# A change to a kernel

A Trainium2 kernel in raw Bass. Each change is traced through the code before it is run; then its result is given, and at the end why.

## The inputs

From the reference program:

~~~python
kernel_name = 'mk_seq_postln_d4_jaxref_r8_6b11e8'
~~~

The reference program's inputs, by name, type and shape:

~~~text
L0_attn_x: float32 [4, 512, 128]
L0_attn_time_decay: float32 [128, 1]
L0_attn_time_first: float32 [128, 1]
L0_attn_time_mix: float32 [1, 1, 128]
L0_attn_Wk: float32 [128, 128]
L0_attn_Wv: float32 [128, 128]
L0_attn_Wr: float32 [128, 128]
L0_attn_Wo: float32 [128, 128]
L0_ffn_W: float32 [8, 128, 128]
L0_ffn_b: float32 [8, 128]
L0_ffn_logits: float32 [8]
L0_ffn_u: float32 [8]
L1_attn_Wq: float32 [8, 8]
L1_attn_Wk: float32 [8, 8]
L1_attn_Wv: float32 [8, 8]
L1_attn_W_out: float32 [128, 128]
L1_attn_b_out: float32 [128]
L1_ffn_gate_w: float32 [8, 128]
L1_ffn_gate_b: float32 [8]
L1_ffn_w1: float32 [8, 128, 176]
L1_ffn_b1: float32 [8, 176]
L1_ffn_w3: float32 [8, 128, 176]
L1_ffn_b3: float32 [8, 176]
L1_ffn_w2: float32 [8, 176, 128]
L1_ffn_b2: float32 [8, 128]
L1_ffn_sw1: float32 [128, 176]
L1_ffn_sb1: float32 [176]
L1_ffn_sw3: float32 [128, 176]
L1_ffn_sb3: float32 [176]
L1_ffn_sw2: float32 [176, 128]
L1_ffn_sb2: float32 [128]
L2_attn_wq: float32 [128, 128]
L2_attn_wk: float32 [128, 128]
L2_attn_wv: float32 [128, 128]
L2_attn_wo: float32 [128, 128]
L2_ffn_ln1_w: float32 [128]
L2_ffn_ln2_w: float32 [128]
L2_ffn_wqkv: float32 [192, 128]
L2_ffn_wo: float32 [128, 128]
L2_ffn_gate_w: float32 [8, 128]
L2_ffn_w13: float32 [8, 512, 128]
L2_ffn_w2: float32 [8, 128, 256]
L3_attn_Wq: float32 [128, 128]
L3_attn_bq: float32 [128]
L3_attn_Wk: float32 [128, 32]
L3_attn_bk: float32 [32]
L3_attn_Wv: float32 [128, 32]
L3_attn_bv: float32 [32]
L3_attn_Wo: float32 [128, 128]
L3_attn_bo: float32 [128]
L3_attn_slopes: float32 [16]
L3_ffn_ln1_g: float32 [128]
L3_ffn_ln1_b: float32 [128]
L3_ffn_w1: float32 [512, 128]
L3_ffn_b1: float32 [512]
L3_ffn_ln2_g: float32 [512]
L3_ffn_ln2_b: float32 [512]
L3_ffn_w2: float32 [128, 512]
L3_ffn_b2: float32 [128]
~~~

## The kernel

This version passes the check below. Parts that the changes do not touch are left out, as marked.

~~~python
from contextlib import ExitStack
import numpy as np
import concourse.bass as bass
from concourse import mybir
F32 = mybir.dt.float32
BF16 = mybir.dt.bfloat16
ALU = mybir.AluOpType
ACT = mybir.ActivationFunctionType
AX_X = mybir.AxisListType.X
AX_XY = mybir.AxisListType.XY
P = 128
NB = 4
T = 512
NT = T // P
H = 16
HD = P // H
GH = 4
NG = H // GH
PARTS = 3
STACK = HD * PARTS * PARTS
ALIBI = 2 * PARTS
ROWS_SHIFT = P - PARTS
VW = 32
E = 8
NGATE = 9
MASKED = -1.0e30
FLT_MAX = 3.0e38
LN_EPS = 1e-5
(L0_MIX, L0_LINEAR, L1_ATTN, L1_MOE, L2_ATTN, L2_GQA, L2_MOE, L3_ATTN, L3_FFN) = range(9)
LAST = L3_FFN
NORMS = {L0_MIX: ("ln",), L0_LINEAR: ("ln",), L1_ATTN: ("ln",), L1_MOE: ("ln",), L2_ATTN: ("ln", "rms"),
         L2_GQA: ("rms",), L2_MOE: ("ln",), L3_ATTN: ("ln", "ln"), L3_FFN: ("ln",)}
# ... lines 33 to 39 stand in the diff
    dict(phase=L2_ATTN, kv=H, scale=HD ** -0.5, causal=True, rope=0, alibi=False),
    dict(phase=L2_GQA, kv=NG, scale=HD ** -0.5, causal=True, rope=1, alibi=False),
    dict(phase=L3_ATTN, kv=NG, scale=1.0, causal=True, rope=None, alibi=True),
]
PREP_USES = [5 if c["rope"] is not None else 3 for c in LAYERS]
PREP_BASE = [sum(NB * n for n in PREP_USES[:i]) for i in range(4)]
CHAINS = [(0,), (1, 2), (3,)]
_WHOLE = [(t, [j]) for t in range(NT) for j in range(GH)]
_CAUSAL = [(t, [j]) for t in range(2) for j in range(GH)] + [(2, [0, 1]), (2, [2, 3]), (3, [0, 1, 2, 3])]
ST_ITEMS = [_CAUSAL if c["causal"] else _WHOLE for c in LAYERS]
S_ITEMS = [[(NT - 1 - t, js) for t, js in _CAUSAL] if c["causal"] else _WHOLE for c in LAYERS]
NI = [len(x) for x in S_ITEMS]
ITEM_BASE = [sum(NB * NG * n for n in NI[:i]) for i in range(4)]
S_ORDER = [[0, 1, 5] * 5 + [1] if n == 16 else ([0, 1, 5] * 4)[:n] for n in NI]
def s_back(L, i):
# ... lines 55 to 63 left out
    before = chain[at - 1] if at else None
    after = chain[at + 1] if at + 1 < len(chain) else None
    is_first, is_last = isinstance(b, int) and b == 0, isinstance(b, int) and b == NB - 1
    last_block = None if is_first and before is None else (before, NB - 1) if is_first else (L, b - 1)
    next_block = None if is_last and after is None else (after, 0) if is_last else (L, b + 1)
    prev = (L, b, g - 1) if g else last_block and (*last_block, NG - 1)
    follow = (L, b, g + 1) if g < NG - 1 else next_block and (*next_block, 0)
    ahead = (L, b, g + 2) if g < 2 else next_block and (*next_block, g - 2)
    return prev, follow, ahead, next_block if g == 0 else None, last_block
NORM_BESIDE, LINEAR_SUM_BESIDE, LINEAR_NORM_BESIDE = 0, 5, 7
XT_BESIDE, LINEAR_BESIDE, LINEAR_XT_BESIDE = 3, 4, 11
SHIFT_BESIDE = {0: 7, 1: 4, 3: 4}
AFTER = {L1_MOE: 1, L2_MOE: 3}
PE_START = {L1_MOE: {0: 0, 1: 1, 2: 2, 3: 3, 4: 4}, L2_MOE: {0: 0, 1: 1, 2: 2}}
DVE_START = {L1_MOE: {0: 0, 1: 1, 2: 2, 3: 3}, L2_MOE: {3: 2}}
ACT_START = {L1_MOE: {4: ["v"], 6: ["q0"], 7: ["q1"], 8: ["k0"], 9: ["k1"]}, L2_MOE: {1: ["q"], 2: ["k"], 6: ["q1"], 8: ["k1"]}}
PE_PREP = {True: {0: 0, 2: 1, 4: 2, 6: 3, 8: 4}, False: {0: 0, 2: 1, 4: 2}}
DVE_PREP = {True: {0: 0, 2: 1, 4: 2, 6: 3}, False: {5: 2}}
ACT_PREP = {True: {0: ["xts"], 4: ["q0"], 6: ["q1"], 8: ["v", "k0"], 9: ["k1"]},
# ... lines 83 to 94 stand in the diff
BEFORE = {L1_MOE: 0, L2_MOE: 2}
MOE_CHUNKS = {L1_MOE: 13, L2_MOE: 16}
MOE_BASE = {L1_MOE: 0, L2_MOE: NB * 13}
W_COLS, _at = {}, 0
for _n, _w in [("l0_k", P), ("l0_v", P), ("l0_r", P), ("l0_o", P), ("l1_out", P),
               ("l2_q", P), ("l2_qs", P), ("l2_k", P), ("l2_ks", P), ("l2_v", P), ("l2_o", P),
               ("g_q", P), ("g_qs", P), ("g_k", 32), ("g_ks", 32), ("g_v", 32), ("g_o", P),
               ("l3_q", P), ("l3_k", 32), ("l3_v", 32), ("l3_o", P), ("l1_gate", E), ("l2_gate", E)]:
    W_COLS[_n] = (_at, _at + _w)
    _at += _w
W_TOTAL = _at
C_COLS, _at = {}, 0
for _n, _w in [("decay", 1), ("first", 1), ("mix", 1), ("ln1_w", 1), ("ln2_w", 1), ("bq", 1), ("bk", 1),
               ("f_ln1_g", 1), ("f_ln1_b", 1), ("f_ln2_g", 4), ("f_ln2_b", 4), ("m_b1", 13), ("m_b3", 13)]:
# ... lines 109 to 137 left out
def end_at(L, b):
    return EARLIER if is_last(b) and any(L == c[-1] for c in CHAINS) else LATER
def at_least(eng, sem, count):
    if isinstance(count, int) and count <= 0:
        return
    eng.wait_ge(sem, count)
def build(nc, d):
    ctx = ExitStack()
    with ctx:
        def sb(name, shape, dt=F32):
            return ctx.enter_context(nc.sbuf_tensor(name, shape, dt))
        def sem(name):
            return ctx.enter_context(nc.semaphore(name))
# ... lines 151 to 179 left out
        QS = sb("QS", [P, H, T], BF16)
        KS = sb("KS", [P, H, T], BF16)
        PQ = sb("PQ", [P, PARTS, T], BF16)
        PK = sb("PK", [P, PARTS, T], BF16)
        QF = sb("QF", [P, T])
        KF = sb("KF", [P, T])
        RA = sb("RA", [P, 2, T])
        SA = sb("RB", [P, 2, T + 1])
        RB = SA[:, :, 0:T]
        W0 = RA[:, :, :].rearrange("p a (n d) -> p (a n) d", d=P)
        VST = sb("VST", [P, NT, P])
        VA = sb("VA", [P, NT, H, VW])
        PT = [sb(f"PT{i}", [P, GH, T]) for i in range(2)]
        M = [sb(f"M{i}", [P, NT * GH]) for i in range(2)]
        MR = sb("MR", [P, NT * GH])
        MS = [sb(f"MS{i}", [P, NT, PARTS, GH], BF16) for i in range(2)]
# ... lines 196 to 204 stand in the diff
        slope_p = sb("slope_p", [H, PARTS], BF16)
        slope_w = sb("slope_w", [H, PARTS, T], BF16)
        YB = sb("YB", [P, NT, P])
        N1 = sb("N1", [P, NT, P])
        N2 = sb("N2", [P, NT, P])
        ST = sb("ST", [P, NT, 6])
        MV = sb("MV", [P, NT, 2])
        MS2 = sb("MS2", [P, NT])
        VE = sb("VE", [P, NT])
        RSTD = sb("RSTD", [P, NT])
        neg_half = sb("neg_half", [P, NT])
        bqs = sb("bqs", [P, 1])
        GL = sb("GL", [P, NB * NT, E])
        GE = sb("GE", [P, NB * NT, E])
# ... lines 219 to 222 left out
        GW = sb("GW", [P, NB * NT, NGATE])
# ... lines 224 to 243 left out
        qt0 = S1[0]
        LD_1 = 16 * (4 + 3 * H + 4)
        ld_c, ld_w0 = sem("load_first"), sem("load_l0_weights")
        ld_x, ld_0, ld_w, ld_1, ld_m1, ld_m2, ld_f = (sem("load_" + n) for n in
                                                      ("x", "l0", "weights", "l1", "moe1", "moe2", "ffn"))
        pool_const = sem("pool_const")
        pool_passed, pe_passed, dve_passed, sp_passed = sem("pool_passed"), sem("pe_passed"), sem("dve_passed"), sem("sp_passed")
        y_ready, y_added, var_ready, rstd_ready, normed, x_saved, xt_ready, xt_evac, out_done = (sem(n) for n in (
            "pe_y", "dve_y_added", "dve_var", "pool_rstd", "dve_normed", "pool_x_saved", "pe_xt", "act_xt", "dma_out"))
        z_sem, z2_sem, sel_ready, xm0_ready, xm_ready, kvr_ready, km_ready, ke_ready, rwkv_ready = (sem(n) for n in (
            "act_z", "dve_z", "dve_sel", "pool_xm0", "dve_xm", "pe_kvr", "dve_km", "act_ke", "dve_rwkv"))
        c0a, c0b, sg_ready = sem("act_cols0"), sem("dve_cols0"), sem("act_sigmoid")
        kv_ready, wkv_ready, gated = sem("dve_kv"), sem("dve_wkv"), sem("pool_gated")
        (proj_ready, prep_evac, parts_ready, parts_stored, v_placed, s_ready, max_done, m_split, mt_ready, m_evac,
         st_ready, exp_done, pv_done, o_evac, xts_ready, alibi_rows) = (sem(n) for n in (
# ... lines 259 to 266 stand in the diff
        stack_landed = [sem(f"dma_stack{g}") for g in range(NG)]
        shift_landed = [sem(f"dma_shift{i}") for i in range(2)]
        (lg_ready, gm_ready, ge_ready, gw_ready, gt_ready, gt_evac, rwb_ready, ab_ready, a_evac, u_ready, s1_ready,
         h_ready, yc_done) = (sem(n) for n in (
             "pe_logits", "dve_gmax", "act_gexp", "dve_gates", "pe_gates_t", "act_gates_t", "pool_rwb", "pe_ab", "act_a", "dve_u",
             "act_silu", "dve_h", "pe_chunk"))
        gates_placed, summed = sem("pool_gates"), sem("dve_summed")
        (qs_ready, qm_ready, fu_ready, fb_ready, fg_ready, fv_ready, fr_ready, fn_ready, ft_ready, ft_evac) = (sem(n) for n in (
            "dve_absum", "pe_absum", "pe_up", "dve_up", "act_gelu", "dve_fvar", "pool_frstd", "dve_fnorm", "pe_ft", "act_ft"))
# ... lines 276 to 282 stand in the diff
            return CC[0:rows, C_COLS[name][0] + i:C_COLS[name][0] + i + 1]
        def rc(name):
            return RC[:, R_COLS[name][0]:R_COLS[name][1]]
        def blk(t, b):
            return t[:, b * T:(b + 1) * T] if isinstance(b, int) else t[:, bass.ds(b * T, T)]
        def tiles(ap, n=NT):
            return ap.rearrange("p (a b) -> p a b", a=n)
        Y = bank[6]
        block = ctx.enter_context(nc.Block())
        NEXT_BIAS = {L0_MIX: lambda: BSEL[:, :], L0_LINEAR: lambda: rc("b_out"), L2_MOE: lambda: rc("bo"),
                     L3_ATTN: lambda: rc("f_b2")}
        def attn_weights(L):
            return [(WQKV1[:, 0, :], None, WQKV1[:, 1, :], None, WQKV1[:, 2, :], wc("l1_out")),
                    (wc("l2_q"), wc("l2_qs"), wc("l2_k"), wc("l2_ks"), wc("l2_v"), wc("l2_o")),
                    (wc("g_q"), wc("g_qs"), wc("g_k"), wc("g_ks"), wc("g_v"), wc("g_o")),
# ... lines 298 to 304 left out
        def item(L, b, g, i=0):
# ... lines 306 to 314 left out
        def xt_bank(p, b):
            here = p in (L1_ATTN, L2_ATTN, L2_GQA, L3_ATTN) and not (is_last(b) and p != L2_ATTN)
            return bank[6] if here else bank[7]
# ... lines 318 to 338 left out
        def _(sp):
# ... lines 340 to 354 left out
            for i, n in enumerate(("l1_wq", "l1_wk", "l1_wv")):
                for h in range(H):
                    sp.dma_start(WQKV1[h * HD:(h + 1) * HD, i, h * HD:(h + 1) * HD], d[n]).then_inc(ld_1, 16)
# ... lines 358 to 368 left out
            def store_parts(L, b):
                B = b + NB * L
                nk = LAYERS[L]["kv"] * HD
                for g in range(NG):
                    at_least(sp, stack_landed[g], B * 32)
                at_least(sp, parts_ready, B * 2 + 1)
                for j in range(PARTS):
                    sp.dma_start(bass.AP(tensor=scr_q, offset=j * T, ap=[[9 * T, P], [3 * T, 3], [1, T]]),
                                 PQ[:, :, :]).then_inc(parts_stored, 16)
                at_least(sp, parts_ready, B * 2 + 2)
                for i in range(PARTS):
                    sp.dma_start(bass.AP(tensor=scr_k, offset=3 * i * T, ap=[[9 * T, nk], [T, 3], [1, T]]),
                                 PK[0:nk, :, :]).then_inc(parts_stored, 16)
                at_least(sp, parts_stored, (B + 1) * 96)
            def load_stack(L, b, g):
# ... lines 384 to 388 left out
                sp.dma_start(QS[0:STACK, g * GH:(g + 1) * GH, :],
                             bass.AP(tensor=scr_q, offset=g * GH * STACK * T, ap=[[T, STACK], [STACK * T, GH], [1, T]])
                             ).then_inc(stack_landed[g], 16)
                n = GH if LAYERS[L]["kv"] == H else 1
                sp.dma_start(KS[0:STACK, g * n:(g + 1) * n, :],
                             bass.AP(tensor=scr_k, offset=g * n * STACK * T, ap=[[T, STACK], [STACK * T, n], [1, T]])
# ... lines 395 to 399 left out
                                 MSB[g % 2][i * GH:(i + 1) * GH, :]).then_inc(shift_landed[g % 2], 16)
            def passed(b):
                if not isinstance(b, int):
                    sp.sem_inc(sp_passed, 1)
            def store_o(L, b, g):
                sp.wait_ge(o_evac, U(L, b, g) + 1)
                passed(b)
                if g == 0:
                    at_least(sp, o_landed, (b + NB * L) * 32)
                    passed(b)
                sp.dma_start(bass.AP(tensor=scr_o, offset=g * P * T, ap=[[T, P], [1, T]]), OT[:, :]).then_inc(o_stored, 16)
            def load_o(L, b):
                B = b + NB * L
                sp.wait_ge(o_stored, (U(L, b, NG - 1) + 1) * 16)
# ... lines 414 to 432 stand in the diff
                    sp.wait_ge(st_ready, ITEM_BASE[L])
                    for i in range(PARTS):
                        for k in range(2):
                            r = STACK + 2 * i + k
                            sp.dma_start(QS[r:r + 1, :, :], slope_w[:, i, :]).then_inc(alibi_rows, 16)
                    sp.dma_start(KS[STACK:STACK + ALIBI, 0:NG, :], d["kpos"]).then_inc(alibi_rows, 16)
                if starts_chain(L):
                    store_parts(L, 0)
                    for g in range(3):
                        load_stack(L, 0, g)
                    load_shift(L, 0, 0)
                def unit(L, b, g):
                    prev, follow, ahead, prep, end = neighbours(L, b, g)
                    if g == 0:
                        load_stack(L, b, 3)
                    if g >= 2 and ahead:
                        load_stack(ahead[0], ahead[1], g - 1)
                    if prev:
                        store_o(*prev)
                    if follow:
                        load_shift(*follow)
                    if end and g == 0:
                        load_o(*end)
# ... lines 456 to 470 stand in the diff
            sp.dma_start(MW1[:, :], d["m2_w1"]).then_inc(ld_m2, 16)
            sp.dma_start(MW3[:, :], d["m2_w3"]).then_inc(ld_m2, 16)
            sp.dma_start(MW2[:, :, :], d["m2_w2"]).then_inc(ld_m2, 16)
            attention_sp(2)
            attention_sp(3)
            with sp.Fori(0, NB) as b:
                sp.wait_ge(normed, b + 4 * LAST + 1)
                sp.dma_start(d["out"][bass.ds(b, 1)].rearrange("a (t p) c -> p (a t) c", p=P), N1[:, :, :]).then_inc(out_done, 16)
            sp.wait_ge(out_done, 16 * NB)
        @block.gpsimd
        def _(pool):
            g = nc.gpsimd
            def wait(sem, count):
                at_least(pool, sem, count)
                if not isinstance(count, int):
                    pool.sem_inc(pool_passed, 1)
# ... lines 487 to 492 left out
            def shifted(b):
# ... lines 494 to 496 left out
                xs = XTP[:, b, 0:T] if isinstance(b, int) else XTP[:, bass.ds(b, 1), 0:T].rearrange("p a b -> p (a b)")
                g.tensor_tensor(XM0, xs, cols0[:, 0:1].to_broadcast([P, T]), ALU.mult).then_inc(xm0_ready, 1)
# ... lines 499 to 504 left out
            g.memset(VA[:, :, :, HD:HD + 1], 1.0)
            g.memset(RWT[:, :], 0.0).then_inc(pool_const, 1)
            pool.drain()
            def rstd(idx, eps):
                wait(var_ready, idx + 1)
                g.tensor_scalar(VE[:, :], MS2[:, :], eps, 1.0, ALU.add, ALU.mult)
                pool.drain()
                g.tensor_tensor(RSTD[:, :], VE[:, :], neg_half[:, :], ALU.pow).then_inc(rstd_ready, 1)
            def post_root(p, b):
                n0 = norm_index(p, b)
                if p == L2_GQA:
                    wait(var_ready, n0 + 1)
                    g.tensor_copy(blk(X1, b), YB[:, :, :].rearrange("p a b -> p (a b)")).then_inc(x_saved, 1)
                rstd(n0, LN_EPS)
            def post_save(p, b):
# ... lines 520 to 523 left out
                wait(normed, pi + 1) if len(NORMS[p]) == 1 else wait(var_ready, n0 + 2)
                if p in NEXT_BIAS:
                    if p == L0_MIX:
                        wait(sel_ready, 1)
# ... lines 528 to 537 left out
            def layer0_pool(b):
# ... lines 539 to 544 left out
                wait(wkv_ready, b + 1)
                wait(sg_ready, b + 1)
                g.tensor_tensor(KV, KV, SG, ALU.mult).then_inc(gated, 1)
# ... lines 548 to 551 left out
            def prep_pool(L, b):
                B = b + NB * L
# ... lines 554 to 556 left out
                nk = c["kv"] * HD
                for i, (f, parts, n) in enumerate(((QF, PQ, P), (KF, PK, nk))):
                    x = "qk"[i]
                    if rope:
                        wait(prep_evac, base + 2 * i + 2)
                        g.tensor_tensor(f[0:n, :], RA[0:n, i, :], RB[0:n, i, :], ALU.add).then_inc(rotated, 1)
                        pool.drain()
                    else:
                        wait(prep_evac, base + i + 1)
                    wait(cast_done, B * 4 + 1 + CASTS[rope].index(x + "0" if rope else x))
                    g.tensor_tensor(RA[0:n, i, :], f[0:n, :], parts[0:n, 0, :], ALU.subtract).then_inc(rest_ready, 1)
                    wait(cast_done, B * 4 + 1 + CASTS[rope].index(x + "1"))
                    pool.drain()
                    g.tensor_tensor(parts[0:n, 2, :], RA[0:n, i, :], parts[0:n, 1, :], ALU.subtract).then_inc(parts_ready, 1)
            def place_v(L, b, gg):
                c = LAYERS[L]
                n = GH if c["kv"] == H else 1
                wait(prep_evac, (b + 1) * PREP_USES[L] + PREP_BASE[L])
                wait(pv_done, (U(L, b, gg) - 3) * NT)
                g.tensor_copy(VA[:, :, gg * n:(gg + 1) * n, 0:HD],
                              VST[:, :, gg * n * HD:(gg + 1) * n * HD].rearrange("p t (h e) -> p t h e", e=HD)
                              ).then_inc(v_placed, 1)
            def shift(L, b, gg):
                m = M[gg % 2][:, :].rearrange("p (t j) -> p t j", j=GH)
                r = MR[:, :].rearrange("p (t j) -> p t j", j=GH)
                to = MS[gg % 2]
                wait(max_done, item(L, b, gg, NI[L]))
                wait(mt_ready, U(L, b, gg) - 1)
                g.tensor_copy(to[:, :, 0, :], m)
                pool.drain()
                g.tensor_tensor(r, m, to[:, :, 0, :], ALU.subtract)
                pool.drain()
                g.tensor_copy(to[:, :, 1, :], r)
                pool.drain()
                g.tensor_tensor(to[:, :, 2, :], r, to[:, :, 1, :], ALU.subtract).then_inc(m_split, 1)
            def start_pool(L):
                if L:
                    prep_pool(L, 0)
                for gg in range(3):
# ... lines 596 to 605 stand in the diff
                    shift(L, 0, 0)
                    shift(L, 0, 1)
                def unit(L, b, gg):
                    prev, follow, ahead, prep, end = neighbours(L, b, gg)
                    if gg == 0:
                        place_v(L, b, 3)
                    if prep:
                        prep_pool(*prep)
                    if gg == 1 and end:
                        scale_o(*end)
                        post_root(LAYERS[end[0]]["phase"], end[1])
                    if gg == 2 and end:
                        post_save(LAYERS[end[0]]["phase"], end[1])
                    if gg == 2 and ahead:
# ... lines 620 to 626 left out
            def moe_pool(p):
                def body(b):
                    if p == L1_MOE:
                        wait(gt_evac, b * 2 + 2)
                        if not is_first(b):
                            wait(y_ready, b + NB * p)
                        g.tensor_copy(RWB[:, :], blk(RW9, b)).then_inc(rwb_ready, 1)
                    else:
                        pool.wait_ge(gw_ready, gate_part(p, int(is_last(b))) + 1)
                        if not is_first(b):
                            wait(summed, b * E)
                        here = GW[:, b * NT:(b + 1) * NT, 0:E] if isinstance(b, int) else GW[:, bass.ds(b * NT, NT), 0:E]
                        g.tensor_copy(gates_here[:, :, :], here).then_inc(gates_placed, 1)
                    if is_first(b):
                        scale_o(BEFORE[p], NB - 1)
                        post(LAYERS[BEFORE[p]]["phase"], NB - 1)
# ... lines 643 to 657 left out
            def ffn_root(b):
                wait(fv_ready, b + 1)
                g.tensor_scalar(FVE[:, :], FMS[:, :], LN_EPS, 1.0, ALU.add, ALU.mult)
# ... lines 661 to 673 left out
        def _(act):
# ... lines 675 to 692 left out
            a.activation(cols0[:, 3:4], cc("first"), ACT.Exp).then_inc(c0a, 1)
# ... lines 694 to 712 left out
            def prep_act(L, b, what):
                c = LAYERS[L]
                B = b + NB * L
                base = b * PREP_USES[L] + PREP_BASE[L]
                nk = c["kv"] * HD
# ... lines 718 to 726 left out
                elif what == "v":
# ... lines 728 to 730 left out
                    at_least(act, v_placed, B * NG)
                    a.activation(VST[:, :, 0:nk], tiles(prep_bank(L, b, "v")[:, :])[:, :, 0:nk], ACT.Copy).then_inc(prep_evac, 1)
                elif what in ("q", "k"):
                    act.wait_ge(proj_ready, base + i + 1)
                    at_least(act, parts_ready, B * 2 - 1 + i)
                    at_least(act, parts_stored, B * 96)
                    if c["alibi"]:
                        k = dict(func=ACT.Identity, scale=HD ** -0.5 if i == 0 else 1.0, bias=bqs[:, :] if i == 0 else cc("bk", rows=n))
                    else:
                        k = dict(func=ACT.Copy)
                    a.activation(parts[0:n, 0, :], prep_bank(L, b, what)[0:n, :], **k).then_inc(cast_done, 1)
                    a.activation(f[0:n, :], prep_bank(L, b, what)[0:n, :], **k).then_inc(prep_evac, 1)
                elif what[1] == "0":
                    act.wait_ge(rotated, b * 2 + (NB * 2 * (L - 1) + i + 1))
                    at_least(act, parts_stored, B * 96)
                    a.activation(parts[0:n, 0, :], f[0:n, :], ACT.Copy).then_inc(cast_done, 1)
                else:
                    act.wait_ge(rest_ready, B * 2 + i + 1)
# ... lines 749 to 754 left out
            def o_out(L, u, g):
                act.wait_ge(pv_done, (u + 1) * NT)
                at_least(act, o_stored, u * 16)
                a.activation(OT[:, :], bank[4][:, :], ACT.Copy).then_inc(o_evac, 1)
            def attention_act(L):
# ... lines 760 to 764 left out
                def unit(L, b, g):
                    u = U(L, b, g)
                    prev, follow, ahead, prep, end = neighbours(L, b, g)
                    for i, (kt, js) in enumerate(ST_ITEMS[L]):
# ... lines 769 to 782 left out
                        if end and (g, i) == end_at(L, b)["out"]:
                            xt_out(LAYERS[end[0]]["phase"], end[1])
                        if L in GATED_BY and is_last(b) and (g, i) == GATES_AT:
# ... lines 786 to 793 left out
            def moe_act(p):
                L = BEFORE[p]
                n = MOE_CHUNKS[p]
                def body(b):
                    k0 = b * n + MOE_BASE[p]
                    for c in range(n):
# ... lines 800 to 808 left out
                        if is_first(b):
                            if c == LAST_OUT_AT:
# ... lines 811 to 845 left out
        def _(dve):
# ... lines 847 to 854 left out
            def norm(kind, src, dst, idx, first):
                stats(src)
                if kind == "ln":
                    v.tensor_copy(MS2[:, :], MV[:, :, 1]).then_inc(var_ready, 1)
                else:
                    v.tensor_tensor(MS2[:, :], MV[:, :, 0], MV[:, :, 0], ALU.mult)
                    dve.drain()
                    v.tensor_tensor(MS2[:, :], MS2[:, :], MV[:, :, 1], ALU.add).then_inc(var_ready, 1)
            def scale(kind, src, dst, idx):
                dve.wait_ge(rstd_ready, idx + 1)
                for i in range(NT):
                    if kind == "ln":
                        r = v.tensor_scalar(dst[:, i, :], src[:, i, :], MV[:, i, 0:1], RSTD[:, i:i + 1], ALU.subtract, ALU.mult)
                    else:
                        r = v.tensor_scalar(dst[:, i, :], src[:, i, :], RSTD[:, i:i + 1], None, ALU.mult)
# ... lines 870 to 886 left out
            def post_stats(p, b):
                norm(NORMS[p][0], YB, N1, 0, True)
# ... lines 889 to 895 left out
            def post_stats2(p, b):
                if len(NORMS[p]) == 2:
                    norm(NORMS[p][1], N1, N2, 1, False)
# ... lines 899 to 901 left out
            def mixed(b):
                xb = XTP[:, b, 1:T + 1] if isinstance(b, int) else XTP[:, bass.ds(b, 1), 1:T + 1].rearrange("p a b -> p (a b)")
                dve.wait_ge(xm0_ready, b + 1)
                v.scalar_tensor_tensor(XM, xb, cc("mix"), XM0, ALU.mult, ALU.add).then_inc(xm_ready, 1)
            dve.wait_ge(ld_c, 32)
            v.tensor_scalar(cols0[:, 0:1], cc("mix"), -1.0, 1.0, ALU.mult, ALU.add).then_inc(c0b, 1)
# ... lines 908 to 913 left out
            def pick():
# ... lines 915 to 922 left out
                v.scalar_tensor_tensor(sel0[:, 7, :], sel0[:, 6, :], sel0[:, 4, 3:4], rev[:, :], ALU.is_ge, ALU.mult)
# ... lines 924 to 928 left out
                for i in range(E):
                    b0 = rc("l0_b")[:, i * P:(i + 1) * P]
                    if i == 0:
                        v.tensor_scalar(WSEL[:, :], W0[:, 0, :], sel0[:, 8, 0:1], None, ALU.mult)
                        r = v.tensor_scalar(BSEL[:, :], b0, sel0[:, 8, 0:1], None, ALU.mult)
                    else:
                        v.scalar_tensor_tensor(WSEL[:, :], W0[:, i, :], sel0[:, 8, i:i + 1], WSEL[:, :], ALU.mult, ALU.add)
                        r = v.scalar_tensor_tensor(BSEL[:, :], b0, sel0[:, 8, i:i + 1], BSEL[:, :], ALU.mult, ALU.add)
# ... lines 937 to 939 left out
            def layer0_dve(b):
# ... lines 941 to 948 left out
                v.tensor_tensor(KV, KE, bank[1][:, :], ALU.mult).then_inc(kv_ready, 1)
                dve.drain()
                for i, src in enumerate((KV, KE)):
                    v.tensor_tensor_scan(SA[:, i, 1:T + 1], cols0[:, 2:3].to_broadcast([P, T]), src, 0.0, ALU.mult, ALU.add)
# ... lines 953 to 960 left out
                v.scalar_tensor_tensor(KV, KV, cols0[:, 3:4], SA[:, 0, 0:T], ALU.mult, ALU.add).then_inc(wkv_ready, 1)
                v.scalar_tensor_tensor(KE, KE, cols0[:, 3:4], SA[:, 1, 0:T], ALU.mult, ALU.add)
# ... lines 963 to 965 left out
                v.reciprocal(KE, KE)
# ... lines 967 to 971 left out
                v.tensor_tensor(RWKV, KV, KE, ALU.mult).then_inc(rwkv_ready, 1)
# ... lines 973 to 980 left out
            def prep_dve(L, b, i):
                c = LAYERS[L]
                B = b + NB * L
                base = b * PREP_USES[L] + PREP_BASE[L]
                what = prep_uses(L)[i]
                nk = c["kv"] * HD
                if what == "v":
                    if c["alibi"]:
                        dve.wait_ge(proj_ready, base + i + 1)
                        at_least(dve, v_placed, B * NG)
                        v.tensor_tensor(VST[:, :, 0:nk], tiles(prep_bank(L, b, "v")[:, :])[:, :, 0:nk],
                                        rc("bv").rearrange("p (a b) -> p a b", a=1).to_broadcast([P, NT, nk]), ALU.add).then_inc(prep_evac, 1)
                elif c["rope"] is not None:
# ... lines 994 to 996 left out
                    at_least(dve, parts_ready, B * 2 - 1 + k)
                    v.tensor_tensor((RB if sw else RA)[0:n, k, :], prep_bank(L, b, what)[0:n, :], tables[0:n, c["rope"], int(sw), :],
                                    ALU.mult).then_inc(prep_evac, 1)
            def reduce(L, b, g, i):
                t, js = S_ITEMS[L][i]
                kl = k_to(L, t)
                dve.wait_ge(s_ready, item(L, b, g, i) + 1)
                if i == 0:
                    at_least(dve, m_split, U(L, b, g) - 1)
                if masked_by_reduce(L, t):
                    at = t * GH + js[0]
                    if not isinstance(b, int):
                        dve.sem_inc(dve_passed, 1)
                    v.tensor_tensor_reduce(masked_scores[S_ORDER[L][i]][:, 0:kl], bank[S_ORDER[L][i]][:, 0:kl], maskw[:, T - kl:T], -1.0, FLT_MAX,
                                           ALU.add, ALU.min, M[g % 2][:, at:at + 1]).then_inc(max_done, 1)
# ... lines 1012 to 1022 stand in the diff
                if starts_chain(L):
                    for g in range(2):
                        for i in range(NI[L]):
                            reduce(L, 0, g, i)
                            if g == 0 and i == NORM_BESIDE:
                                post_norm(L0_MIX if L == 0 else p - 1, NB - 1)
                                post_stats2(L0_MIX if L == 0 else p - 1, NB - 1)
                            if g == 0 and L == 0 and i == LINEAR_SUM_BESIDE:
                                post_sum(L0_LINEAR, NB - 1)
                                post_stats(L0_LINEAR, NB - 1)
                            if g == 0 and L == 0 and i == LINEAR_NORM_BESIDE:
                                post_norm(L0_LINEAR, NB - 1)
                                post_stats2(L0_LINEAR, NB - 1)
                def unit(L, b, g):
                    u = U(L, b, g)
                    prev, follow, ahead, prep, end = neighbours(L, b, g)
                    for i in range(NI[L]):
                        if ahead and i < NI[ahead[0]]:
                            reduce(*ahead, i)
                        if prep:
# ... lines 1043 to 1050 stand in the diff
                            post_stats(LAYERS[end[0]]["phase"], end[1])
                        if end and (g, i) == end_at(L, b)["norm"]:
                            post_norm(LAYERS[end[0]]["phase"], end[1])
                        if end and (g, i) == end_at(L, b)["stats2"]:
                            post_stats2(LAYERS[end[0]]["phase"], end[1])
                        if end and (g, i) == end_at(L, b)["norm2"]:
                            post_norm2(LAYERS[end[0]]["phase"], end[1])
                        if L == 3 and is_last(b) and (g, i) == TERNARY_ABS_AT:
                            ternary_sums()
                        if L == 3 and is_last(b) and (g, i) == TERNARY_AT:
                            ternary()
                        if L == 0 and is_last(b) and (g, i) == SLOPES_AT:
                            slopes()
                        if L in GATED_BY and is_last(b):
                            if (g, i) == GATES_AT:
                                gates(GATED_BY[L], 0)
                            if GATED_BY[L] == L1_MOE and g == 3 and i in GATES_T_AT:
                                gates_out(GATED_BY[L], GATES_T_AT[i], bank[0])
                                gates_out(GATED_BY[L], GATES_T_AT[i], bank[1], True)
                sequence(L, unit, dve.Fori)
            def top(src, onehot, tmp, mx):
# ... lines 1072 to 1077 left out
                v.tensor_tensor(tmp, tmp, rev[:, :].rearrange("p (a b) -> p a b", a=1).to_broadcast([P, n, E]), ALU.mult)
# ... lines 1079 to 1083 left out
            def gates(p, part, steps=range(3)):
# ... lines 1085 to 1095 left out
                if 1 in steps:
# ... lines 1097 to 1099 left out
                    v.reciprocal(mx, mx)
                    dve.drain()
                    v.tensor_tensor(ge, ge, bc(mx), ALU.mult)
# ... lines 1103 to 1109 left out
                if 2 in steps:
                    v.scalar_tensor_tensor(gb, go, MASKED, gb, ALU.mult, ALU.add)
# ... lines 1112 to 1118 left out
                    v.tensor_tensor(w, ge, go, ALU.mult)
                    dve.drain()
                    if p == L2_MOE:
                        v.tensor_reduce(mx, w, AX_X, ALU.add)
                        dve.drain()
                        v.reciprocal(mx, mx)
                        dve.drain()
                        v.tensor_tensor(w, w, bc(mx), ALU.mult).then_inc(gw_ready, 1)
# ... lines 1127 to 1141 left out
            def add_expert(b, e):
# ... lines 1143 to 1145 left out
                for i in range(NT):
                    y, gate = bank[4 + e % 2][:, i * P:(i + 1) * P], gates_here[:, i, e:e + 1]
                    if e == 0:
                        k = v.tensor_scalar(routed[:, i, :], y, gate, None, ALU.mult)
                    else:
                        k = v.scalar_tensor_tensor(routed[:, i, :], y, gate, routed[:, i, :], ALU.mult, ALU.add)
                k.then_inc(summed, 1)
                dve.drain()
            def moe_dve(p):
                n = MOE_CHUNKS[p]
                before = LAYERS[BEFORE[p]]["phase"]
                def body(b):
                    k0 = b * n + MOE_BASE[p]
                    first = isinstance(b, int) and b == 0
                    for c in range(n):
                        dve.wait_ge(a_evac, k0 + c + 1)
                        if p == L1_MOE:
                            at_least(dve, s1_ready, b * n + c + 1 - back(p, c, 2))
                            v.scalar_tensor_tensor(U1[c % 2], bank[2 + c % 2][:, :], cc("m_b3", c), A1[c % 2], ALU.add, ALU.mult).then_inc(u_ready, 1)
                            dve.wait_ge(s1_ready, b * n + c + 1)
                        at_least(dve, yc_done, k0 + c + 1 - back(p, c, NH1[p]))
                        if p == L1_MOE:
                            v.tensor_tensor(H1[c % NH1[p]], bank[4 + c % 2][:, :], S1[c % 2], ALU.mult).then_inc(h_ready, 1)
                        else:
                            v.tensor_tensor(H1[c % NH1[p]], bank[2 + c % 2][:, :], A1[c % 2], ALU.mult).then_inc(h_ready, 1)
                            if c >= 4 and c % 2 == 0:
                                add_expert(b, c // 2 - 2)
# ... lines 1173 to 1180 stand in the diff
                        if c == (LAST_NORM_AT if first else NORM_AT):
                            post_norm(*end)
                            post_stats2(*end)
                        if first and LATE_GATES_AT <= c < LATE_GATES_AT + 3:
                            gates(p, 1, [c - LATE_GATES_AT])
                        if p == L1_MOE and first and c == LATE_T_AT:
                            gates_out(p, NB - 1, bank[7])
                            gates_out(p, NB - 1, bank[7], True)
                        if is_last(b) and c in DVE_START[p]:
                            prep_dve(AFTER[p], 0, DVE_START[p][c])
                for_inner_blocks(dve, body)
                if p == L2_MOE:
                    add_expert(NB - 1, E - 2)
                    add_expert(NB - 1, E - 1)
# ... lines 1195 to 1201 left out
            def ternary():
                w2 = FW2[:, :, :].rearrange("p a b -> p (a b)")
                dve.wait_ge(qm_ready, 1)
                v.tensor_scalar(qa[:, 0, 2:4], bank[5][:, 0:2], 1.0 / (T * P), 1e-5, ALU.mult, ALU.max).then_inc(qm_used, 1)
                dve.drain()
                v.reciprocal(qa[:, 0, 4:6], qa[:, 0, 2:4])
                dve.drain()
                v.reciprocal(qa[:, 0, 6:8], qa[:, 0, 4:6])
                dve.drain()
                for i, w in enumerate((FW1[:, :], w2)):
                    v.tensor_scalar(qt0[:, :], w, qa[:, 0, 4 + i:5 + i], 12582912.0, ALU.mult, ALU.add)
# ... lines 1213 to 1215 left out
                    v.tensor_scalar(qt0[:, :], qt0[:, :], -1.0, qa[:, 0, 6 + i:7 + i], ALU.max, ALU.mult)
# ... lines 1217 to 1223 left out
            def slopes():
                dve.wait_ge(ld_f, 48)
                v.tensor_scalar(bqs[:, :], cc("bq"), HD ** -0.5, None, ALU.mult)
# ... lines 1227 to 1234 left out
                v.tensor_copy(slope_w[:, :, :], slope_p[:, :].rearrange("p (a b) -> p a b", b=1).to_broadcast([H, PARTS, T])).then_inc(slope_ready, 1)
# ... lines 1236 to 1249 left out
                    v.bn_stats(FST[:, i, :], HG[b % 2][:, i, :])
                dve.drain()
                for i in range(NT):
                    v.bn_aggr(FMV[:, i, :], FST[:, i, :])
                dve.drain()
                v.tensor_copy(FMS[:, :], FMV[:, :, 1]).then_inc(fv_ready, 1)
            def ffn_norm(b):
                dve.wait_ge(fr_ready, b + 1)
                for i in range(NT):
                    r = v.tensor_scalar(HG[b % 2][:, i, :], HG[b % 2][:, i, :], FMV[:, i, 0:1], FRSTD[:, i:i + 1], ALU.subtract, ALU.mult)
                r.then_inc(fn_ready, 1)
            for b in range(NB + 1):
                if b > 0:
                    ffn_norm(b - 1)
# ... lines 1264 to 1270 stand in the diff
                else:
                    post_sum(LAST, b - 2)
                    post_stats(LAST, b - 2)
                if b < NB:
                    ffn_stats(b)
                if b == 1:
                    post_norm(L3_ATTN, NB - 1)
                    post_stats2(L3_ATTN, NB - 1)
                    post_norm2(L3_ATTN, NB - 1)
                elif b > 1:
                    post_norm(LAST, b - 2)
            post_sum(LAST, NB - 1)
            post_stats(LAST, NB - 1)
            post_norm(LAST, NB - 1)
        @block.tensor
        def _(pe):
            mm = nc.tensor.matmul
            tr = nc.tensor.transpose
            def xt(p, b, to):
# ... lines 1290 to 1318 left out
            def layer0_pe(b):
                if not is_first(b):
                    mix_y(b - 1)
                    xt(L0_MIX, b - 1, bank[7])
# ... lines 1323 to 1330 left out
                if not is_first(b):
                    xt(L0_LINEAR, b - 1, bank[7])
            def prep_pe(L, b, i):
                c = LAYERS[L]
                B = b + NB * L
# ... lines 1336 to 1408 left out
            def attention_pe(L):
                c = LAYERS[L]
                p = c["phase"]
                if starts_chain(L):
# ... lines 1413 to 1417 left out
                    for g in range(2):
                        for i in range(NI[L]):
# ... lines 1420 to 1425 left out
                            if g == 0 and i == XT_BESIDE:
                                xt(L0_MIX if L == 0 else p - 1, NB - 1, bank[7])
                            if g == 0 and L == 0 and i == LINEAR_BESIDE:
                                linear_y(NB - 1)
                            if g == 0 and L == 0 and i == LINEAR_XT_BESIDE:
                                xt(L0_LINEAR, NB - 1, bank[7])
                def unit(L, b, g):
                    u = U(L, b, g)
                    prev, follow, ahead, prep, end = neighbours(L, b, g)
                    for i in range(NI[L]):
# ... lines 1436 to 1449 left out
                        if end and (g, i) == Y_AT:
                            pe.wait_ge(prep_evac, preps_before(L, b))
                            pe.wait_ge(ao_ready, end[1] + NB * end[0] + 1)
                            y_out(AOT, attn_weights(end[0])[5], end[1], LAYERS[end[0]]["phase"])
                        if end and (g, i) == end_at(L, b)["xt"]:
                            xt(LAYERS[end[0]]["phase"], end[1], bank[6])
# ... lines 1456 to 1459 left out
                        if L in GATED_BY and is_last(b):
                            if g == 2 and i in LOGITS_AT:
                                logits(GATED_BY[L], LOGITS_AT[i], bank[5])
                            if GATED_BY[L] == L1_MOE and g == 3 and i in GATES_T_AT:
                                gates_t(GATED_BY[L], GATES_T_AT[i], bank[0])
                                gates_t(GATED_BY[L], GATES_T_AT[i], bank[1], True)
# ... lines 1466 to 1471 left out
            def last_y(L):
                pe.wait_ge(ao_ready, NB * L + NB)
                pe.wait_ge(m_evac, U(L, NB - 1, NG - 1) + 1)
                y_out(AOT, attn_weights(L)[5], NB - 1, LAYERS[L]["phase"], bank[7])
# ... lines 1476 to 1478 left out
            def logits(p, b, to):
                pe.wait_ge(xt_evac, NB * (p - 1) + b + 1)
                first = 0 if b < GATED_FIRST else b
                if b == 0:
                    pe.wait_ge(max_done, ITEM_BASE[BEFORE[p]] + NB * NG * NI[BEFORE[p]])
                for i in range(b * NT, (b + 1) * NT):
                    at = (i - first * NT) * E
# ... lines 1486 to 1501 left out
            def moe_pe(p):
                L = BEFORE[p]
# ... lines 1504 to 1547 left out
                def body(b):
                    first = isinstance(b, int) and b == 0
                    for c in range(n):
                        if c == 0 and not first:
                            down(b - 1, n - 2)
                        up(b, c)
                        if c == 1 and not first:
# ... lines 1555 to 1562 left out
                        if first:
                            if c == LAST_Y_AT:
                                last_y(L)
                            if c == LAST_XT_AT:
                                xt(LAYERS[L]["phase"], NB - 1, bank[7])
# ... lines 1568 to 1572 left out
                        elif c == XT_AT:
                            if is_last(b):
                                pe.wait_ge(prep_evac, PREP_BASE[AFTER[p]] + PREP_USES[AFTER[p]])
                            xt(p, b - 1, bank[7])
# ... lines 1577 to 1615 left out
            for b in range(NB + 1):
# ... lines 1617 to 1620 left out
                if b == 2:
                    xt(L3_ATTN, NB - 1, bank[7])
# ... lines 1623 to 1625 left out
def _rotary(interleaved):
    freqs = np.float32(1.0) / np.float32(10000.0) ** (np.arange(0, HD, 2, dtype=np.float32) / np.float32(HD))
    angle = np.arange(T, dtype=np.float32)[None, :] * freqs[:, None].astype(np.float32)
    ch = np.arange(P) % HD
    f = ch // 2 if interleaved else ch % (HD // 2)
    sign = np.where((ch % 2 == 0) if interleaved else (ch < HD // 2), -1.0, 1.0).astype(np.float32)
    return np.stack([np.cos(angle)[f], np.sin(angle)[f] * sign[:, None]]).astype(np.float32)
def _swap(n, interleaved):
    ch = np.arange(n)
    return ch ^ 1 if interleaved else ch ^ (HD // 2)
def kernel(**inputs):
# ... lines 1637 to 1662 left out
    cols = {"decay": a["L0_attn_time_decay"], "first": a["L0_attn_time_first"], "mix": a["L0_attn_time_mix"],
# ... lines 1664 to 1703 left out
    arrays["slopes"] = c(a["L3_attn_slopes"].reshape(H, 1))
    pad = np.zeros((P - STACK, H, T))
# ... lines 1706 to 1712 left out
    d = {n: nc.dram_tensor("in_" + n, v.shape, mybir.dt.from_np(v.dtype), kind="ExternalInput").ap() for n, v in arrays.items()}
    d["out"] = nc.dram_tensor("out_x", (NB, T, P), F32, kind="ExternalOutput").ap()
# ... lines 1715 to 1717 left out
~~~

## The check

Each version is built for the chip and then run in the instruction-level simulator with its race detector on. The run must end, and the outputs must be finite and agree with the reference within bounds. A version can fail by a data race, a semaphore race, a deadlock, NaN or inf, wrong values, a read of memory that it has not written, or a refusal by the build. The simulator fills memory that was never written with NaN and refuses most reads of bytes that still belong to an earlier tile.

## Change 1, to the kernel above

~~~diff
--- before.py
+++ after.py
@@ -33,7 +33,8 @@
 NH1 = {L1_MOE: 5, L2_MOE: 4}
 SUM_AT, NORM_AT, XT_AT, XT_OUT_AT = {L1_MOE: 1, L2_MOE: 2}, 3, 5, 5
 DOWN_AT = 3
-LAST_R_AT, LAST_Y_AT, LAST_SUM_AT, LAST_NORM_AT, LAST_XT_AT, LAST_OUT_AT = 1, 5, 5, 7, 8, 8
+LAST_R_AT = {2: (0, 1), 3: (2, 3)}
+LAST_Y_AT, LAST_SUM_AT, LAST_NORM_AT, LAST_XT_AT, LAST_OUT_AT = 5, 5, 7, 8, 8
 NORM_BASE = [sum(NB * len(NORMS[q]) for q in range(p)) for p in range(9)]
 LAYERS = [
     dict(phase=L1_ATTN, kv=H, scale=P ** -0.5, causal=False, rope=None, alibi=False),
@@ -83,12 +84,13 @@
             False: {0: ["xts"], 1: ["q"], 3: ["k"], 4: ["q1"], 5: ["v"], 6: ["k1"]}}
 CASTS = {True: ["q0", "q1", "k0", "k1"], False: ["q", "k", "q1", "k1"]}
 SHIFT_T_AT, O_OUT_AT = 3, 3
-RECIP_AT, Y_AT, Y_SUM_AT, Y_STATS_AT = (1, 0), (1, 9), (1, 10), (1, 10)
-LATER = dict(norm=(2, 3), stats2=(2, 5), norm2=(3, 3), xt=(3, 6), out=(3, 7))
-EARLIER = dict(norm=(2, 3), stats2=(2, 3), norm2=(2, 6), xt=(2, 8), out=(2, 9))
+RECIP_AT = {(0, 11): 0, (1, 0): 1, (1, 1): 2, (1, 2): 3}
+Y_AT, Y_SUM_AT, Y_STATS_AT = (1, 7), (1, 8), (1, 8)
+LATER = dict(norm=(2, 2), stats2=(2, 5), norm2=(3, 3), xt=(3, 6), out=(3, 7))
+EARLIER = dict(norm=(2, 2), stats2=(2, 2), norm2=(2, 4), xt=(2, 6), out=(2, 7))
 GATED_FIRST = NB - 1
-LOGITS_AT, GATES_AT = {4: 0, 6: 1, 10: 2}, (3, 0)
-GATES_T_AT = {9: 0, 11: 1, 13: 2}
+LOGITS_AT, GATES_AT = {2: 0, 4: 1, 9: 2}, (2, 9)
+GATES_T_AT = {5: 0, 7: 1, 9: 2}
 TERNARY_ABS_AT, TERNARY_SUM_AT, TERNARY_AT, SLOPES_AT = (2, 0), (2, 1), (2, 8), (3, 12)
 LATE_LOGITS_AT, LATE_GATES_AT, LATE_T_AT = 9, 9, 12
 GATED_BY = {0: L1_MOE, 2: L2_MOE}
@@ -196,9 +198,7 @@
         MSB = [sb(f"MSB{i}", [PARTS * GH, T], BF16) for i in range(2)]
         OT = sb("OT", [P, T])
         OU = sb("OU", [P, T])
-        sums = sb("sums", [P, H * T // P])
-        recips = sb("recips", [P, H * T // P])
-        recips_wide = sb("recips_wide", [P, T])
+        OS = sb("OS", [P, T])
         AOT = sb("AOT", [P, T])
         slope = sb("slope", [H, 1])
         slope_r = sb("slope_r", [H, 1])
@@ -259,8 +259,7 @@
              "pe_proj", "prep_evac", "pool_parts", "dma_parts", "pool_v", "pe_scores", "dve_max", "dve_shift",
              "pe_shift", "act_shift", "pe_scores_t", "act_exp", "pe_pv", "act_o",
              "pool_xts", "dma_alibi"))
-        o_stored, o_landed, recip_done, recip_stored, recip_landed, ao_ready = (sem(n) for n in (
-            "dma_o_stored", "dma_o_landed", "dve_recip", "dma_recip_stored", "dma_recip_landed", "pool_ao"))
+        o_stored, o_landed, recip_done, ao_ready = (sem(n) for n in ("dma_o_stored", "dma_o_landed", "dve_recip", "pool_ao"))
         qm_used, tern_ready = sem("dve_absum_used"), sem("dve_ternary")
         slope_ready = sem("dve_slope")
         rotated, rest_ready, cast_done = sem("pool_rotated"), sem("pool_rest"), sem("act_cast")
@@ -276,7 +275,6 @@
         scr_q = nc.dram_tensor("scr_q", [H * STACK * T], BF16, kind="Internal").ap().tensor
         scr_k = nc.dram_tensor("scr_k", [H * STACK * T], BF16, kind="Internal").ap().tensor
         scr_o = nc.dram_tensor("scr_o", [NG * P * T], F32, kind="Internal").ap().tensor
-        scr_r = nc.dram_tensor("scr_r", [H * T], F32, kind="Internal").ap().tensor
         def wc(name):
             return WC[:, W_COLS[name][0]:W_COLS[name][1]]
         def cc(name, i=0, rows=P):
@@ -414,19 +412,8 @@
                 passed(b)
                 at_least(sp, ao_ready, B)
                 passed(b)
-                sp.dma_start(sums[:, :], bass.AP(tensor=scr_o, offset=HD * T, ap=[[32 * T, H], [T // HD, HD], [1, T // HD]])).then_inc(o_landed, 16)
+                sp.dma_start(OS[:, :], bass.AP(tensor=scr_o, offset=HD * T, ap=[[32 * T, H], [0, HD], [1, T]])).then_inc(o_landed, 16)
                 sp.dma_start(OU[:, :], bass.AP(tensor=scr_o, offset=0, ap=[[32 * T, H], [T, HD], [1, T]])).then_inc(o_landed, 16)
-            def store_recip(L, b):
-                B = b + NB * L
-                sp.wait_ge(recip_done, B + 1)
-                passed(b)
-                at_least(sp, recip_landed, B * 16)
-                passed(b)
-                sp.dma_start(bass.AP(tensor=scr_r, offset=0, ap=[[T // HD, P], [1, T // HD]]), recips[:, :]).then_inc(recip_stored, 16)
-            def load_recip(L, b):
-                sp.wait_ge(recip_stored, (b + NB * L + 1) * 16)
-                passed(b)
-                sp.dma_start(recips_wide[:, :], bass.AP(tensor=scr_r, offset=0, ap=[[T, H], [0, HD], [1, T]])).then_inc(recip_landed, 16)
             def attention_sp(L):
                 if LAYERS[L]["alibi"]:
                     sp.wait_ge(slope_ready, 1)
@@ -456,15 +443,10 @@
                     if prep:
                         store_parts(*prep)
                         load_stack(*prep, 0)
-                    if end and g == 1:
-                        store_recip(*end)
-                        load_recip(*end)
                 sequence(L, unit, sp.Fori)
                 if ends_chain(L):
                     store_o(L, NB - 1, NG - 1)
                     load_o(L, NB - 1)
-                    store_recip(L, NB - 1)
-                    load_recip(L, NB - 1)
             attention_sp(0)
             attention_sp(1)
             sp.wait_ge(xt_evac, 4 * (L1_MOE + 1))
@@ -596,10 +578,9 @@
                     place_v(L, 0, gg)
             def scale_o(L, b):
                 B = b + NB * L
-                wait(o_landed, (B + 1) * 32)
-                wait(recip_landed, (B + 1) * 16)
+                wait(recip_done, (B + 1) * NT)
                 wait(y_ready, b + NB * LAYERS[L]["phase"])
-                g.tensor_tensor(AOT[:, :], OU[:, :], recips_wide[:, :], ALU.mult).then_inc(ao_ready, 1)
+                g.tensor_tensor(AOT[:, :], OU[:, :], OS[:, :], ALU.mult).then_inc(ao_ready, 1)
             def attention_pool(L):
                 p = LAYERS[L]["phase"]
                 if starts_chain(L):
@@ -1012,11 +993,11 @@
                     return
                 v.tensor_reduce(M[g % 2][:, t * GH + js[0]:t * GH + js[-1] + 1], tiles(bank[S_ORDER[L][i]][:, 0:kl * len(js)], len(js)),
                                 AX_X, ALU.max, negate=True).then_inc(max_done, 1)
-            def recip(L, b):
-                B = b + NB * L
-                dve.wait_ge(o_landed, (B + 1) * 32)
-                at_least(dve, recip_stored, B * 16)
-                v.reciprocal(recips[:, :], sums[:, :]).then_inc(recip_done, 1)
+            def recip(L, b, i):
+                if i == 0:
+                    dve.wait_ge(o_landed, (b + NB * L + 1) * 32)
+                here = OS[:, i * P:(i + 1) * P]
+                v.reciprocal(here, here).then_inc(recip_done, 1)
             def attention_dve(L):
                 c = LAYERS[L]
                 p = c["phase"]
@@ -1043,8 +1024,8 @@
                             at = DVE_PREP[LAYERS[prep[0]]["rope"] is not None]
                             if i in at:
                                 prep_dve(*prep, at[i])
-                        if end and (g, i) == RECIP_AT:
-                            recip(*end)
+                        if end and (g, i) in RECIP_AT:
+                            recip(*end, RECIP_AT[g, i])
                         if end and (g, i) == Y_SUM_AT:
                             post_sum(LAYERS[end[0]]["phase"], end[1])
                         if end and (g, i) == Y_STATS_AT:
@@ -1173,8 +1154,9 @@
                             elif c in (0, 2) and not first:
                                 add_expert(b - 1, E - 2 + c // 2)
                         end = (before, NB - 1) if first else (p, b - 1)
-                        if first and c == LAST_R_AT:
-                            recip(BEFORE[p], NB - 1)
+                        if first and c in LAST_R_AT:
+                            for i in LAST_R_AT[c]:
+                                recip(BEFORE[p], NB - 1, i)
                         if c == (LAST_SUM_AT if first else SUM_AT[p]):
                             post_sum(*end, bank[7] if first else Y)
                             post_stats(*end)
@@ -1264,7 +1246,8 @@
                 if b < NB:
                     ffn_bias(b)
                 if b == 0:
-                    recip(3, NB - 1)
+                    for i in range(NT):
+                        recip(3, NB - 1, i)
                 elif b == 1:
                     post_sum(L3_ATTN, NB - 1, bank[7])
                     post_stats(L3_ATTN, NB - 1)
~~~

### Trace

**Step 1. The diff, hunk by hunk.**
- Constants: `LAST_R_AT` becomes `{2: (0, 1), 3: (2, 3)}`.
- `RECIP_AT` becomes a dict over (g, i). `Y_AT`, `Y_SUM_AT`, `LATER`, `EARLIER`, `LOGITS_AT`, `GATES_AT` and `GATES_T_AT` move earlier.
- Buffers: `sums`, `recips` and `recips_wide` go; `OS` [P, T] F32 comes. SBUF use falls.
- Semaphores `recip_stored` and `recip_landed` go, and so does DRAM `scr_r`.
- `load_o`: the sum rows are loaded broadcast into `OS`. `store_recip` and `load_recip` go, with their calls in `unit` and at the chain end.
- `scale_o`: waits `recip_done >= (B+1)*NT` and multiplies `OU` by `OS`.
- `recip(L, b, i)`: in place on 128 columns of `OS`. Only i == 0 waits for `o_landed`.
- Call sites of `recip`: `attention_dve`, `moe_dve`, and the FFN loop at b == 0.

**Step 2. The broadcast load.** The source is offset `HD*T` with `[[32*T, H], [0, HD], [1, T]]`. It takes row 8 of each 32-row head, eight times, giving 16*8*512 = 65536 elements, which is 128*512. The old load began at the same row, cut into eight pieces of 64. A source may repeat elements, and each destination element is named once. The shape is that of the removed `recips_wide` load. This is legal and addresses the right rows.

**Step 3. Reuse of OS and OU.** Could `load_o` overwrite `OS` too soon? It keeps `at_least(sp, ao_ready, B)`. `ao_ready` is raised by the multiply that reads both `OU` and `OS`, after the reciprocals. For B = 1 it waits for 1, which is block 0's multiply. That line closes the reuse side.

**Step 4. The removed waits.** `scale_o` lost `o_landed` and `recip_landed`. The second has no producer left. The first now has to come through DVE: `recip(…, 0)` waits `(B+1)*32`, which covers both DMAs, then raises `recip_done`. That chain holds if call i == 0 runs for each block, ahead of calls 1 to 3. All four increments are needed to reach `(B+1)*4`.

**Step 5. Does call 0 run in layer 0?** `LAYERS[0]` has `causal=False`, so `S_ITEMS` is `_WHOLE` with 4*4 = 16 items, and `NI[0]` = 16. The DVE `unit` runs `for i in range(NI[L])`, i = 0..15. At b = 0 `end` is None, since chain (0,) has nothing before it. At b = 1, `end` = (0, 0):
- (0, 11) calls piece 0 and waits `o_landed >= 32`.
- (1, 0), (1, 1), (1, 2) call pieces 1, 2, 3, so `recip_done` = 4.

Pool waits for (0+1)*4 = 4, which matches. b = 2 and b = 3 give 8 and 12. The last block is handled in the first MoE block at c = 2 and 3 (pieces 0, 1, then 2, 3), giving 16. `LAST_Y_AT` = 5 comes later. Layer 0 is complete.

**Step 6. The moved gate places in layer 0.** Do logits in `bank[5]` meet live scores at g = 2? In the last block of a chain end, `ahead` for g >= 2 depends on `next_block`, which is None. `logits` for b == 0 also waits for all of `max_done`. So `bank[5]` is free. Logits for block 2 are at i = 9, after `EARLIER` xt (2, 6) and out (2, 7), and they wait on `xt_evac`. `gates_t` on banks 0 and 1 is in g = 3, when no scores remain. The body of `gates` is partly left out, but its start at (2, 9) does not precede the logits at (2, 9). No conflict shows in the printed lines.

**Step 7. Does call 0 run in the causal layers?** The other three layer entries have `causal=True`. `_CAUSAL` has 2*4 = 8 items, plus (2,[0,1]), (2,[2,3]) and (3,[0,1,2,3]), a total of 11. So `NI` = [16, 11, 11, 11], and i runs 0..10. The key (0, 11) is never met in layers 1, 2 or 3, while (1, 0), (1, 1) and (1, 2) are. The old `RECIP_AT` = (1, 0) was inside both ranges. The other new positions have i at most 9 and fit 11 items; `SLOPES_AT` (3, 12) is guarded by `L == 0`.

**Step 8. First effect, layer 1, b = 1.** `end` = (1, 0), B = 4. SP at g = 0 issues `load_o(1, 0)`, writing `OS` and `OU` and raising `o_landed` towards 160. DVE passes g = 0 with no `recip` call. At (1, 0) it runs `recip(1, 0, 1)` on `OS[:, 128:256]`, and `if i == 0` skips the wait.

Can another wait order this access after the DMA? Printed waiters on `o_landed` are `recip` with i == 0, and SP's `store_o` at g == 0 of a block. The latter, for block 1 of layer 1, waits (1+4)*32 = 160, but it is issued from `unit` at g = 1 as `store_o(*prev)`. Its result reaches DVE only through DMAs that SP issues later, and DVE's (1, 0) takes `s_ready` and `m_split` for stages ahead that do not consume `OS`. The DVE wait at (1, 0) is for items of group 3 of the same block and concerns loads that SP issued earlier, ahead of `load_o`. DVE has by then waited, directly or through other engines, neither for `o_landed` >= 160 nor for any DMA that SP issued after `load_o`, so nothing orders the `OS` write before the reciprocal that reads and rewrites those bytes.

**Step 9. Second effect.** Pool's `scale_o(1, 0)` waits `(4+1)*4` = 20. `recip_done` was 16 and gains only 3, giving 19. `ao_ready` is then not raised, PE stops at `Y_AT` (1, 7), and DVE's `post_sum` at (1, 8) needs that result. DVE cannot reach block 2 to add more. This hangs on every schedule if the run goes that far.

**Step 10. Remaining places.** The FFN loop at b == 0 calls all four pieces, and the MoE sites call all four too. In-place pieces are disjoint columns of an SBUF tensor, legal for DVE. Nothing there repairs the missing piece in causal layers.

**Step 11. Weighing.** Two consequences of one fault are certain: `RECIP_AT` names item 11 where causal layers have items 0..10. The unordered reciprocal on `OS` executes at (1, 0) to (1, 2) of layer 1, block 1. The stall at 19 of 20 needs those instructions first. With the race detector on, the race should be reported before the hang, so a data race is forecast, with deadlock as the nearest alternative.

Verdict before the run: it fails with a data race (chance of passing: 3 in 100).

### Result

The version failed with a data race.

~~~text
RaceCondition: Single-core race (core 0)
READ(OS) without proper synchronization with prior op WRITE(OS) that updates dma_o_landed to 144, but this READ only waited on dma_o_landed >= 128. The prior op is SDMA packets on HWDGE queue of SP (qSPDynamicHW) engines 0,1,2,3,4,5,6,7,8,9,10,11,12,13,14,15 (#251 on engine 0).
Prior Instruction I-466 :  SP DMACopy out=[dt.float32@OS_set:[[512, 128], [1, 1], [1, 512]]] in=[dt.float32@scr_o_set+4096:[[16384, 16], [0, 8], [1, 512]]] queue=qSPDynamicHW mode=Copy oob_is_err=True cce_op=AluOpType.bypass single_packet=False ant_dge_precooked=False  update:S[dma_o_landed]+=16
Current Instruction I-8126 : DVE Reciprocal out=[dt.float32@OS_set+128:[[512, 128], [1, 128]]] in=[dt.float32@OS_set+128:[[512, 128], [1, 128]]]  update:S[dve_recip]++1
~~~

## Trying a fix

Step 7 found it: the key (0, 11) lies beyond the 11 items of a causal layer. The DVE read of OS at +128 is piece 1 of layer 1, block 0, run in block 1's unit. Its write raises dma_o_landed to 144, while DVE had waited only for layer 0's 128. Item 10 exists in every layer.

~~~diff
--- before.py
+++ after.py
@@ -85,5 +85,5 @@
 CASTS = {True: ["q0", "q1", "k0", "k1"], False: ["q", "k", "q1", "k1"]}
 SHIFT_T_AT, O_OUT_AT = 3, 3
-RECIP_AT = {(0, 11): 0, (1, 0): 1, (1, 1): 2, (1, 2): 3}
+RECIP_AT = {(0, 10): 0, (1, 0): 1, (1, 1): 2, (1, 2): 3}
 Y_AT, Y_SUM_AT, Y_STATS_AT = (1, 7), (1, 8), (1, 8)
 LATER = dict(norm=(2, 2), stats2=(2, 5), norm2=(3, 3), xt=(3, 6), out=(3, 7))
~~~

Piece 0 now runs in both the 16-item and the 11-item loops, so each block waits for both loads and raises recip_done by NT. SP issues load_o in unit g = 0 before store_parts, and O_OUT_AT is item 3, so a DVE wait at item 10 should form no cycle. The remaining risk is a fault hidden until now, most likely at the moved gate or Y places, whose waits are partly left out. Chance of passing: 86 in 100.

The patched version passed the check.

The run confirms that piece 0 at item 10 supplies the missing wait and increment; the patched version was not run on a chip. The patch cures the fault and keeps all four pieces. It moves piece 0 in layer 0 one item earlier. The piece in the message is run in block 1's unit but belongs to block 0: the call is `recip(1, 0, 1)`. Putting the four pieces at items 0 to 3 of g = 1 is another place to mend. The moved gate and Y places passed together, and no run tested them alone.

## Why change 1 failed

A wait placed in one piece of split work protects the others only where that piece runs first. Before the change, the single `recip` call at (1, 0), an item of every layer, made the wait itself.

A chip would be harmed: the Trainium skill's DMA page says only the full semaphore count shows that a DMA's data landed. Even with timely data, the count of step 9 hangs by the code (not run).

The trace in hindsight. The forecast was right, by the real cause. Step 7 decided it, and step 8 followed it to the unordered reciprocal. Step 9's second effect, 19 of 20, recounts correctly; the patched version lacks it, because all four keys are reached and the count is 20. The hang itself was not run, since the race was reported first. Step 6 rested partly on left-out lines of `gates`; the patched version keeps those moved gate places, which settles that doubt for the simulator only.

To carry over. When a wait is carried by only the first piece of split work placed by (group, item) keys, check that the first key exists in every layer's item count, and that the pieces reached add up to the consumer's semaphore count.
